# A change to a kernel

A Trainium2 kernel in raw Bass. Each change is traced through the code before it is run; then its result is given, and at the end why.

## The inputs

The reference program's inputs, by name, type and shape:

~~~text
x: float32 [2, 512, 128]
ctx_768: float32 [2, 154, 96]
mask_1x1xSxS2_bk0: bool [1, 1, 512, 154]
L0_xattn_ln_gamma: float32 [128]
L0_xattn_ln_beta: float32 [128]
L0_xattn_Wq: float32 [128, 1024]
L0_xattn_Wkv: float32 [96, 2048]
L0_xattn_Wo: float32 [1024, 128]
L0_xattn_bo: float32 [128]
L0_ffn_gate_w: float32 [8, 128]
L0_ffn_up_w: float32 [8, 128, 128]
L0_ffn_up_b: float32 [8, 128]
L0_ffn_down_w: float32 [8, 128, 128]
L0_ffn_down_b: float32 [8, 128]
L0_ffn_sh_up_w: float32 [128, 128]
L0_ffn_sh_up_b: float32 [128]
L0_ffn_sh_down_w: float32 [128, 128]
L0_ffn_sh_down_b: float32 [128]
L1_xattn_Wq: float32 [128, 512]
L1_xattn_Wk: float32 [96, 512]
L1_xattn_Wv: float32 [96, 512]
L1_xattn_Wo: float32 [512, 128]
L1_xattn_bo: float32 [128]
L1_ffn_Wq: float32 [128, 128]
L1_ffn_Wk: float32 [128, 128]
L1_ffn_Wv: float32 [128, 128]
L1_ffn_Wo: float32 [128, 128]
L1_ffn_g1: float32 [128]
L1_ffn_b1: float32 [128]
L1_ffn_g2: float32 [128]
L1_ffn_b2: float32 [128]
L1_ffn_Wg: float32 [128, 8]
L1_ffn_W1: float32 [8, 128, 64]
L1_ffn_W2: float32 [8, 64, 128]
~~~

## The kernel

This version passes the check below. Parts that the changes do not touch are left out, as marked.

~~~python
import struct
from contextlib import ExitStack
import concourse.bass as bass
from concourse import mybir
F32 = mybir.dt.float32
BF16 = mybir.dt.bfloat16
U32 = mybir.dt.uint32
ALU = mybir.AluOpType
ACT = mybir.ActivationFunctionType
AX = mybir.AxisListType
P = 128
EPS = 1e-5
MINUS_ONES = struct.unpack("<f", bytes([0x80, 0xBF] * 2))[0]
BLOCKED = -float(2.0 ** 100)
LARGEST = float(2.0 ** 127)
def build(nc, t, out):
    B, S, D = t["x"].shape
    _, T, C = t["ctx_768"].shape
    QT = S // P
    R = T - P
    STRIP = 32
    G4 = 4
    DH = 64
    H0 = t["L0_xattn_Wq"].shape[1] // DH
    H1 = t["L1_xattn_Wq"].shape[1] // DH
    E = t["L0_ffn_up_w"].shape[0]
    HS, DS = 16, 8
    XSCALE = float(DH) ** -0.5
    SSCALE = float(DS) ** -0.5
    EH = t["L1_ffn_W1"].shape[2]
    TP = P + STRIP
    assert (B, S, D, DH, QT) == (2, 512, 128, 64, 4) and R <= STRIP and HS * DS == D and 2 * EH == P
    assert C <= P
    ctx = ExitStack()
    with ctx:
        def sb(name, shape, dt=F32):
            return ctx.enter_context(nc.sbuf_tensor(name, shape, dt))
        def sem(name):
            return ctx.enter_context(nc.semaphore(name))
        class Room:
            def __init__(self, tensor):
                self.tensor, self.used = tensor, 0
            def take(self, n, dt=F32):
                v = self.tensor[:, self.used:self.used + n]
                self.used += n
                return v if dt is F32 else v.bitcast(dt)
        NPT = 16
        R1 = sb("R1", [P, 2 * (E + 1), S])
        PT = R1[:, 0:NPT, :]
        PSLOTS = 8
        prob = sb("prob", [P, PSLOTS, G4 * TP])
        turned = sb("turned", [P, 3, S])
        rests = sb("rests", [P, 2, S])
        late = prob[:, :, :].rearrange("p i k -> p (i k)")
        x = sb("x", [P, B, QT, D])
        OT = late[:, 0:2 * S].rearrange("p (c s) -> p c s", s=S)
# ... lines 57 to 71 left out
        ctxr = turned[0:STRIP, 2, B * C:2 * B * C].rearrange("p (b c) -> p b c", b=B)
        ctxT = sb("ctxT", [C, B, TP])
        masku = sb("masku", [P, QT, T], mybir.dt.uint8)
        maskb = sb("maskb", [P, QT, T])
        Wqk = sb("Wqk", [P, 2, D])
        allow = sb("allow", [P, QT, 2])
        class Layer:
            pass
        upw = sb("upw", [P, E + 1, P])
        dnw = sb("dnw", [P, E + 1, D])
        xa = []
        for n, H in enumerate((H0, H1)):
            a = Layer()
            a.n, a.H, a.G, a.C2 = n, H, H // G4, H // 2
            words = H * DH + H // 2 * D + H // 2 * B * T + B * a.G * (G4 + 1) * D
            if n == 0:
                words += H // 2 * B * TP
                words = max(words, (B + 3 + 2 + B * HS // 4 + B * HS // 4) * S + B * QT * HS * STRIP)
            a.words = words
            a.space = sb(f"space{n}", [P, words])
            m = Room(a.space)
            a.Wk = sb(f"Wk{n}", [P, H * DH])
            a.Wv = sb(f"Wv{n}", [P, H * DH])
            a.Wq = m.take(H * DH)
            a.Wo = m.take(H // 2 * D).rearrange("p (c d) -> p c d", d=D)
            a.KT = m.take(H // 2 * B * T).rearrange("p (c b k) -> p c b k", c=H // 2, b=B)
            a.VO = m.take(B * a.G * (G4 + 1) * D).rearrange("p (b g k d) -> p b g k d", b=B, g=a.G, d=D)
            if n == 0:
                VT = m.take(H // 2 * B * TP).rearrange("p (c b k) -> p c b k", c=H // 2, b=B)
            step = E + 1 if n == 0 else H // 2
            a.QT = [R1[:, step * b:step * b + H // 2, :] for b in range(B)]
            a.tiles = [(b, q, g) for b in range(B) for q in range(QT) for g in range(a.G)]
            a.t0 = B * QT * (H0 // G4) * n
            a.r0 = B * QT * n
            xa.append(a)
        tiles = [(a, t) for a in xa for t in range(len(a.tiles))]
        def hidden(n, b):
            if n == 0:
                return R1[:, (E + 1) * b:(E + 1) * (b + 1), :]
            return xa[1].space[:, E // 2 * S * b:E // 2 * S * (b + 1)].rearrange("p (c s) -> p c s", s=S)
        mx = sb("mx", [P, 2, QT, G4])
        nm = sb("nm", [P, 4, G4])
# ... lines 114 to 140 left out
        m = Room(xa[0].space)
        y = m.take(B * QT * D).rearrange("p (b q d) -> p b q d", b=B, q=QT)
        qk = [[m.take(S // 2, BF16) for _ in range(3)] for _ in range(2)]
        qkr = m.take(2 * S).rearrange("p (i s) -> p i s", i=2)
        stackq = [m.take(HS // 2 * S // 2, BF16).rearrange("p (c s) -> p c s", s=S) for _ in range(B)]
        stackk = [m.take(HS // 2 * S // 2, BF16).rearrange("p (c s) -> p c s", s=S) for _ in range(B)]
        TERMS = 6 * DS
        wide_v = QT * HS * STRIP
        m.used = xa[0].words - B * wide_v
        VS = [m.take(wide_v) for _ in range(B)]
        VS = [v.rearrange("p (q h d) -> p q h d", q=QT, h=HS) for v in VS]
        m = Room(late)
        m.used = 2 * S
        OS = m.take(2 * S).rearrange("p (i s) -> p i s", i=2)
        On = m.take(QT * HS * DS).rearrange("p (q h d) -> p q h d", q=QT, h=HS)
        zs = sb("zs", [P, 2, QT, G4])
        scratch = nc.dram_tensor("parts_scratch", [B, 2, 6, P, S], BF16).ap()
        pS = [ctx.enter_context(nc.psum_tensor(f"pS{i}", [P, 1024], F32)) for i in range(2)]
        pT = [ctx.enter_context(nc.psum_tensor(f"pT{i}", [P, 512], F32)) for i in range(2)]
        pC = [ctx.enter_context(nc.psum_tensor(f"pC{i}", [P, 512], F32)) for i in range(2)]
        BANK = {f"{r}{i}": b[i] for r, b in (("S", pS), ("T", pT), ("C", pC)) for i in range(2)}
        FULL = {n: sem(f"{n}_full") for n in BANK}
        FREE = {n: sem(f"{n}_free") for n in BANK}
        RING = {"S": ("S0", "S1"), "T": ("T0", "T1"), "C": ("C0", "C1"), "W": ("T0", "T1", "C1"), "A": ("C0",),
# ... lines 165 to 168 left out
        W = {k: sem(f"ld_{k}") for k in ("x0", "x1", "ctx", "rows", "first", "mask", "Wq0", "Wk0", "Wv0", "Wo0", "bo",
# ... lines 170 to 199 left out
        p_used = sem("p_used")
        stored = sem("stored")
        chain = {e: sem(f"{e}_chain") for e in ("dve", "act", "pool")}
        links = dict.fromkeys(chain, 0)
        block = ctx.enter_context(nc.Block())
        units = [(b, g) for b in range(B) for g in range(HS // G4)]
        PAIRS = [[(2, 1)] * QT] + [[(1, 1)] * QT] * 3 + [[(1, 1), (1, 1), (1, 0), (1, 0)], [(1, 1)] * QT,
                                                         [(1, 0), (1, 0), (0, 0), (0, 0)], [(0, 0)] * QT]
        PARKS = (3, 4)
        TERM_ROWS = (((0, slice(0, 3)), (1, slice(3, 5)), (2, slice(5, 6))),
                     ((0, slice(0, 4, 3)), (0, slice(5, 6)), (1, slice(1, 5, 3)), (2, slice(2, 3))))
        STACK_PARTS = ((0, slice(0, 2)), (0, slice(2, 8)), (1, slice(0, 4)), (1, slice(4, 8)))
        def filled(eng, key):
            bank, turn = at[key]
            eng.wait_ge(FULL[bank], turn + 1)
            return BANK[bank]
        def freed(key):
            return FREE[at[key][0]]
        def taken(eng, key):
            eng.wait_ge(freed(key), at[key][1] + 1)
        def link(eng, name, ins):
            links[name] += 1
            ins.then_inc(chain[name], 1)
            eng.wait_ge(chain[name], links[name])
        CHUNK = (0, P, 3 * P, 4 * P)
        PIECES = ((0, 0, 0, 0, slice(0, 128)), (1, 1, 1, 0, slice(32, 160)),
                  (0, 0, 1, 0, slice(128, 160)), (1, 0, 0, 0, slice(64, 160)),
                  (0, 1, 1, 32, slice(0, 32)), (1, 1, 0, 96, slice(0, 32)),
                  (0, 1, 1, 64, slice(32, 96)), (1, 0, 2, 64, slice(0, 64)),
                  (0, 1, 2, 0, slice(96, 160)))
        @block.tensor
        def _(pe):
            mm = nc.tensor.matmul
            tr = nc.tensor.transpose
            def claim(ring, key):
                bank = RING[ring][uses[ring] % len(RING[ring])]
                assert key not in at, key
                at[key] = (bank, turns[bank])
                if turns[bank]:
                    pe.wait_ge(FREE[bank], turns[bank])
                uses[ring] += 1
                turns[bank] += 1
                return BANK[bank]
            def warm(ring, count):
                bank = RING[ring][uses[ring] % len(RING[ring])]
                if turns[bank]:
                    pe.wait_ge(FREE[bank], turns[bank])
                for _ in range(count):
                    mm(BANK[bank][:, 0:S].rearrange("p (q k) -> p q k", q=QT), identb[:, :],
                       identb[:, :].unsqueeze(1).broadcast_to([P, QT, P]), start=True, stop=True)
            def full(key):
                return FULL[at[key][0]]
            def xt(stage, b, ring="C"):
                pe.wait_ge(xh_ready, stage * B + b + 1)
                ps = claim(ring, ("xT", stage, b))
                for q in range(QT):
                    last = tr(ps[:, q * P:(q + 1) * P], xh[:, b, q, :], ident[:, :])
                last.then_inc(full(("xT", stage, b)), 1)
            def context():
                pe.wait_ge(W["ctx"], 32)
                ps = claim("K", "ctxT")
                for b in range(B):
                    tr(ps[0:C, b * T:b * T + P], ctxm[:, b, :], ident[:, :])
                    last = tr(ps[0:C, b * T + P:(b + 1) * T], ctxr[0:R, b, :], ident[0:R, 0:R])
                last.then_inc(full("ctxT"), 1)
            def first_columns():
                pe.wait_ge(W["first"], 32)
                ps = claim("K", "cols0")
                tr(ps[:, 0:2], rows[0:2, :], ident[0:2, 0:2]).then_inc(full("cols0"), 1)
            def columns():
                pe.wait_ge(W["rows"], 16 * 6)
                ps = claim("T", "cols")
                tr(ps[:, 0:15], rows[0:15, :], ident[0:15, 0:15]).then_inc(full("cols"), 1)
                pe.wait_ge(W["gate"], 16)
                ps = claim("T", "gateT")
                tr(ps[:, 0:E], gwr[:, :], ident[0:E, 0:E]).then_inc(full("gateT"), 1)
            def context_rows(a, what, cs, ring):
# ... lines 277 to 282 left out
                if (what, n, cs[0]) == ("k", 0, 4):
                    pe.wait_ge(W["Wk0b"], 16)
                keys = T if what == "k" else TP
                for c in cs:
                    ps = claim(ring, (what + "T", n, c))
                    mm(ps[:, 0:B * keys].rearrange("p (b k) -> p b k", b=B), w[0:C, c * P:(c + 1) * P],
                       ctxT[:, :, 0:keys], start=True, stop=True).then_inc(full((what + "T", n, c)), 1)
            def folded_values(a, b, g):
                n = a.n
                if (b, g) == (0, 0):
                    pe.wait_ge(W[f"Wo{n}"], 16)
                for c in (2 * g, 2 * g + 1):
                    taken(pe, ("vT", n, c))
                ps = claim("S", ("vo", n, b, g))
                for i, j, k, o, keys in PIECES:
                    r, c = slice(DH * i, DH * (i + 1)), 2 * g + j
                    last = mm(ps[o:o + keys.stop - keys.start, 512 * i + D * k:512 * i + D * (k + 1)],
                              VT[r, c, b, keys], a.Wo[r, c, :], start=True, stop=True, skip_group_check=True)
                last.then_inc(full(("vo", n, b, g)), 1)
            def query(a, b, c, ring="T"):
                n = a.n
                if b == 0 and c == 0:
                    pe.wait_ge(W[f"Wq{n}"], 16)
                if (n, b, c) == (0, 0, 4):
                    pe.wait_ge(W["Wq0b"], 16)
                if c == 0:
                    taken(pe, ("xT", 2 * n, b))
                ps = claim(ring, ("q", n, b, c))
                mm(ps[:, :], a.Wq[:, c * P:(c + 1) * P], xT[:, b, :],
                   start=True, stop=True).then_inc(full(("q", n, b, c)), 1)
            def scores(a, t):
                n = a.n
# ... lines 315 to 321 left out
                for j in range(2):
                    for i in range(2):
                        r, c = slice(DH * i, DH * (i + 1)), 2 * g + j
                        last = mm(ps[:, 512 * i + T * j:512 * i + T * (j + 1)], a.QT[b][r, c, q * P:(q + 1) * P],
                                  a.KT[r, c, b, :], start=True, stop=True, skip_group_check=True)
                last.then_inc(full(("s", n, t)), 1)
            def turn(a, t):
                n, k = a.n, a.t0 + t
                pe.wait_ge(p_ready, k + 1)
                ps = claim("T", ("pt", n, t))
                for j in range(G4):
                    last = tr(ps[:, j * P:(j + 1) * P], prob[:, k % PSLOTS, CHUNK[j]:CHUNK[j] + P], ident[:, :])
                last.then_inc(full(("pt", n, t)), 1)
            def turn_rests(a, row):
                n = a.n
                ps = claim("T", ("pr", n, row))
                for g in range(a.G):
                    k = a.t0 + a.G * row + g
                    if n == 0 and row == 0 and g == 0:
                        pe.wait_ge(pads_ready, 1)
                    last = tr(ps[:, g * P:(g + 1) * P], prob[:, k % PSLOTS, 2 * P:3 * P], ident[:, :])
                last.then_inc(full(("pr", n, row)), 1)
            def values(a, t):
# ... lines 345 to 352 left out
                for j in range(G4):
                    last = mm(ps[:, 0:D], turned[:, k % 3, j * P:(j + 1) * P], a.VO[:, b, g, j, :],
                              start=(g == 0 and j == 0), stop=False, skip_group_check=True)
                last.then_inc(v_used, 1)
            def values_rests(a, row):
                n = a.n
                b = row // QT
                taken(pe, ("pr", n, row))
                ps = BANK[at[("o", n, row)][0]]
                for g in range(a.G):
                    last = mm(ps[:, 0:D], rests[:, (a.r0 + row) % 2, g * P:(g + 1) * P],
                              a.VO[:, b, g, G4, :], start=False, stop=(g == a.G - 1), skip_group_check=True)
                last.then_inc(full(("o", n, row)), 1)
            def step(a, t):
                if t + 2 < len(a.tiles):
                    scores(a, t + 2)
                turn(a, t)
                if t:
                    values(a, t - 1)
                    if t % a.G == 0:
                        values_rests(a, t // a.G - 1)
                if t % a.G == a.G - 1:
                    turn_rests(a, t // a.G)
            def last_step(a):
                values(a, len(a.tiles) - 1)
                values_rests(a, B * QT - 1)
# ... lines 379 to 436 left out
            def gate(n, b, ring="C"):
                taken(pe, ("xT", 1 + 3 * n, b))
                if n == 0:
                    taken(pe, "gateT")
                else:
                    pe.wait_ge(W["Wg"], 16)
                ps = claim(ring, ("gate", n, b))
                for q in range(QT):
                    last = mm(ps[:, q * E:(q + 1) * E], xT[:, b, q * P:(q + 1) * P],
                              gateT[:, :] if n == 0 else Wg[:, :], start=True, stop=True)
                last.then_inc(full(("gate", n, b)), 1)
            def up0(b, k):
                if k == 0:
                    pe.wait_ge(W["upw"], 32)
                ps = claim("S", ("up", 0, b, k))
                for i, e in enumerate(range(2 * k, min(2 * k + 2, E + 1))):
                    last = mm(ps[:, S * i:S * (i + 1)], upw[:, e, :], xT[:, b, :], start=True, stop=True)
                last.then_inc(full(("up", 0, b, k)), 1)
            def up1(b, e):
                if e == 0:
                    pe.wait_ge(W["W1"], 16)
                ps = claim("S", ("up", 1, b, e))
                for i in range(2):
                    w = W1[:, 4 * e + 2 * i:4 * e + 2 * i + 2, :].rearrange("p e h -> p (e h)")
                    last = mm(ps[:, S * i:S * (i + 1)], w, xT[:, b, :], start=True, stop=True)
                last.then_inc(full(("up", 1, b, e)), 1)
            def weight_rows(n, b, ring="C"):
                pe.wait_ge(cparts_ready, B * n + b + 1)
                ps = claim(ring, ("cT", n, b))
                for q in range(QT):
                    last = tr(ps[0:3 * E, q * 64:(q + 1) * 64].bitcast(BF16),
                              cparts[:, b, q, :, :].rearrange("p a e -> p (a e)"), identb[:, :])
                last.then_inc(full(("cT", n, b)), 1)
                if n == 0:
                    ps = claim("C", ("combT", b))
                    for q in range(QT):
                        last = tr(ps[0:E, q * P:(q + 1) * P], comb[:, b, q, :], ident[:, :])
                    last.then_inc(full(("combT", b)), 1)
# ... lines 475 to 580 left out
            def queries_keys(b):
                pe.wait_ge(W["Ws"], 64)
                pe.wait_ge(wqk_ready, 2)
                taken(pe, ("xT", 3, b))
                ps = claim("S", ("qk", b))
                for i in range(2):
                    last = mm(ps[:, S * i:S * (i + 1)], Wqk[:, i, :], xT[:, b, :], start=True, stop=True)
                last.then_inc(full(("qk", b)), 1)
            def value_rows(b):
                ps = claim("T", ("vs", b))
                for q in range(QT):
                    last = mm(ps[:, q * D:(q + 1) * D], xT[:, b, q * P:(q + 1) * P], Ws[:, 2, :],
                              start=True, stop=True)
                last.then_inc(full(("vs", b)), 1)
# ... lines 595 to 609 left out
            def self_attention():
                uu, G = units, HS // G4
                def values(u, kt, half):
                    b, g = uu[u]
                    pv, w = BANK[at[("spv", u)][0]], slice(S // 2 * half, S // 2 * (half + 1))
                    if not half:
                        taken(pe, ("sst", u, kt, G4 - 1))
                    for j in range(G4):
                        last = mm(pv[STRIP * j:STRIP * (j + 1), w], VS[b][:, kt, G4 * g + j, :],
                                  PT[:, 4 * kt + j, w], start=(kt == 0 and half == 0),
                                  stop=(kt == QT - 1 and half == 1), skip_group_check=True)
                    if half:
                        last.then_inc(full(("spv", u)) if kt == QT - 1 else p_used, 1)
                def maxima(u):
                    pe.wait_ge(mp_ready, u + 1)
                    ps = claim("W", ("smT", u))
                    for q in range(QT):
                        last = tr(ps[0:8, q * 64:(q + 1) * 64].bitcast(BF16),
                                  mparts[:, u % 2, q, :, :].rearrange("p a h -> p (a h)"), identb[:, :])
                    last.then_inc(full(("smT", u)), 1)
                def back(u):
                    taken(pe, ("spv", u))
                    ps = claim("S", ("sO", u))
                    for q in range(QT):
                        last = tr(ps[:, q * P:(q + 1) * P], OS[:, u % 2, q * P:(q + 1) * P], ident[:, :])
                    last.then_inc(full(("sO", u)), 1)
                def row_outT(b):
                    taken(pe, ("sO", b * G + G - 1))
                    ps = claim("W", ("onT", b))
                    for q in range(QT):
                        last = tr(ps[:, q * P:(q + 1) * P], On[:, q, :, :].rearrange("p h d -> p (h d)"), ident[:, :])
                    last.then_inc(full(("onT", b)), 1)
                def row_project(b):
                    taken(pe, ("onT", b))
                    ps = claim("S", ("sproj", b))
                    for q in range(QT):
                        last = mm(ps[:, q * D:(q + 1) * D], OT[:, b, q * P:(q + 1) * P], Ws[:, 3, :],
                                  start=True, stop=True)
                    last.then_inc(full(("sproj", b)), 1)
# ... lines 649 to 661 left out
                for u in range(len(uu)):
# ... lines 663 to 666 left out
                    for kt in range(QT):
                        for j in range(G4):
                            c, r = (G4 * g + j) // 2, slice(64 * (j % 2), 64 * (j % 2) + TERMS + 2)
                            ps = claim("W", ("sst", u, kt, j))
                            mm(ps[:, :], stackk[b][r, c, kt * P:(kt + 1) * P], stackq[b][r, c, :],
                               start=True, stop=True).then_inc(full(("sst", u, kt, j)), 1)
                            if j == 1:
                                for _ in range(PAIRS[u][kt][0]):
# ... lines 675 to 722 left out
        def _(act):
            A = nc.scalar
            cp = A.copy
            def xt(stage, b):
                ps = filled(act, ("xT", stage, b))
                if stage in (0, 3, 4):
                    c = {0: 0, 3: 2, 4: 4}[stage]
                    if (stage, b) == (0, 0):
                        taken(act, "cols0")
                    A.activation(xT[:, b, :], ps[:, :], ACT.Identity, bias=cols[:, c + 1:c + 2],
                                 scale=cols[:, c:c + 1]).then_inc(freed(("xT", stage, b)), 1)
                else:
                    cp(xT[:, b, :], ps[:, :]).then_inc(freed(("xT", stage, b)), 1)
            def context_rows(a, what, cs):
                for c in cs:
                    ps = filled(act, (what + "T", a.n, c))
                    if what == "k":
                        last = cp(a.KT[:, c, :, :].rearrange("p b k -> p (b k)"), ps[:, 0:B * T])
                    else:
                        last = cp(VT[:, c, :, :].rearrange("p b k -> p (b k)"), ps[:, 0:B * TP])
                    last.then_inc(freed((what + "T", a.n, c)), 1)
            def folded_values(a, b, g):
                ps = filled(act, ("vo", a.n, b, g))
                cp(a.VO[:, b, g, 0:G4, :].rearrange("p (i j) d -> p i j d", i=2),
                   ps[:, :].rearrange("p (i j d) -> p i j d", i=2, d=D)[:, :, 0:2, :])
                for i in range(2):
                    r = slice(DH * i, DH * (i + 1))
                    last = cp(a.VO[r, b, g, G4, :], ps[r, 512 * i + 2 * D:512 * i + 3 * D])
                last.then_inc(freed(("vo", a.n, b, g)), 1)
            def query(a, b, c):
                ps = filled(act, ("q", a.n, b, c))
                A.activation(a.QT[b][:, c, :], ps[:, :], ACT.Copy, scale=XSCALE).then_inc(freed(("q", a.n, b, c)), 1)
            def rounding(b, k):
                for i in range(2):
                    if k == 0:
                        src = filled(act, ("qk", b))[:, S * i:S * (i + 1)]
                        if b:
                            act.wait_ge(parked[i], 16 * PARKS[i])
                    else:
                        taken(act, ("qk", b))
                        src = qkr[:, i, :]
                    cp(qk[i][k], src).then_inc(rounded[i], 1)
            def value_rows(b):
                ps = filled(act, ("vs", b))
                act.wait_ge(vpads_ready, b + 1)
                cp(VS[b][:, :, :, 0:DS], ps[:, :].rearrange("p (q h d) -> p q h d", q=QT, h=HS))\
                    .then_inc(freed(("vs", b)), 1)
            def exponentials(a, t):
# ... lines 771 to 778 left out
                for j in range(G4):
                    p = prob[:, k % PSLOTS, j * TP:j * TP + T]
                    if n == 0:
                        last = A.activation(p, p, ACT.Exp, bias=nm[:, k % 4, j:j + 1], scale=-1.0,
# ... lines 783 to 788 left out
            def copy_turned(a, t):
                n, k = a.n, a.t0 + t
                ps = filled(act, ("pt", n, t))
                if k >= 3:
                    act.wait_ge(v_used, k - 2)
                cp(turned[:, k % 3, :], ps[:, :]).then_inc(freed(("pt", n, t)), 1)
            def step(a, t):
                copy_turned(a, t)
                if t + 2 < len(a.tiles):
                    exponentials(a, t + 2)
            def columns():
                ps = filled(act, "cols")
                cp(cols[:, 2:15], ps[:, 2:15]).then_inc(freed("cols"), 1)
                ps = filled(act, "gateT")
                cp(gateT[:, :], ps[:, 0:E]).then_inc(freed("gateT"), 1)
            def cross0():
                a = xa[0]
# ... lines 806 to 856 left out
            def gate(n, b):
                act.wait_ge(lg_ready, B * n + b + 1)
                A.activation(ex[:, b, :, :], ex[:, b, :, :], ACT.Exp).then_inc(ex_ready, 1)
            def up0(b, k):
                ps = filled(act, ("up", 0, b, k))
                if b == 0 and k == 0:
                    taken(act, "cols")
                for i, e in enumerate(range(2 * k, min(2 * k + 2, E + 1))):
                    last = A.activation(hidden(0, b)[:, e, :], ps[:, S * i:S * (i + 1)], ACT.Silu,
                                        bias=cols[:, 6 + e:7 + e])
                last.then_inc(freed(("up", 0, b, k)), 1)
            def up1(b, e):
                ps = filled(act, ("up", 1, b, e))
                A.activation(hidden(1, b)[:, 2 * e:2 * e + 2, :].rearrange("p e s -> p (e s)"), ps[:, :],
                             ACT.Relu).then_inc(freed(("up", 1, b, e)), 1)
            def weight_rows(n, b):
                ps = filled(act, ("cT", n, b))
                cp(cT[:, b, :], ps[0:3 * E, 0:256].bitcast(BF16)).then_inc(freed(("cT", n, b)), 1)
                if n == 0:
                    ps = filled(act, ("combT", b))
                    cp(combT[:, b, :], ps[0:E, :]).then_inc(freed(("combT", b)), 1)
            def ffn0():
                for k in range(2, E // 2 + 1):
# ... lines 880 to 891 left out
            def ffn1_first(u, kt):
                u -= len(units) - 2
                if (u, kt) == (0, 1):
                    xt(4, 0)
                if (u, kt) == (0, 3):
                    gate(1, 0)
                    up1(0, 0)
                if (u, kt) == (1, 0):
                    up1(0, 1)
                if (u, kt) == (1, 1):
                    weight_rows(1, 0)
            def ffn1_last():
                xt(4, 1)
                gate(1, 1)
                for e in range(2):
                    up1(1, e)
                weight_rows(1, 1)
            def self_attention():
                uu, G = units, HS // G4
                def maxima(u):
                    ps = filled(act, ("smT", u))
                    if u >= 2:
                        act.wait_ge(mrow_ready, 16 * 4 * (u - 1))
                    cp(mT[:, u % 2, :], ps[0:8, 0:256].bitcast(BF16)).then_inc(freed(("smT", u)), 1)
                def back(u):
                    ps = filled(act, ("spv", u))
                    cp(OS[:, u % 2, :], ps[:, :]).then_inc(freed(("spv", u)), 1)
                def row_outT(b):
                    ps = filled(act, ("onT", b))
                    cp(OT[:, b, :], ps[:, :]).then_inc(freed(("onT", b)), 1)
                maxima(0)
                xt(3, 1)
# ... lines 924 to 949 left out
            act.dma_start(ctxr[0:R, :, :], t["ctx_768"][:, P:T, :].rearrange("b k c -> k b c")).then_inc(W["ctx"], 16)
            half = H0 * DH // 2
            act.dma_start(xa[0].Wk[0:C, 0:half], t["L0_xattn_Wkv"][:, 0:half]).then_inc(W["Wk0"], 16)
            act.dma_start(xa[0].Wq[:, 0:half], t["L0_xattn_Wq"][:, 0:half]).then_inc(W["Wq0"], 16)
            act.dma_start(xa[0].Wk[0:C, half:2 * half], t["L0_xattn_Wkv"][:, half:2 * half]).then_inc(W["Wk0b"], 16)
            act.dma_start(xa[0].Wq[:, half:2 * half], t["L0_xattn_Wq"][:, half:2 * half]).then_inc(W["Wq0b"], 16)
            ps = filled(act, "ctxT")
            cp(ctxT[:, :, 0:T], ps[0:C, 0:B * T].rearrange("c (b k) -> c b k", b=B)).then_inc(freed("ctxT"), 1)
            context_rows(xa[0], "k", (0,))
            ps = filled(act, "cols0")
            cp(cols[:, 0:2], ps[:, 0:2]).then_inc(freed("cols0"), 1)
            xt(0, 0)
            context_rows(xa[0], "k", (2,))
# ... lines 963 to 968 left out
        def _(dve):
            V = nc.vector
            tt = V.tensor_tensor
            def seq(ins):
                link(dve, "dve", ins)
            def statistics(stage, b):
                src = y if stage == 4 else x
                if stage == 0:
                    dve.wait_ge(W[f"x{b}"], 16)
                for q in range(QT):
                    ins = V.bn_stats(stats[:, b, q, :], src[:, b, q, :])
                seq(ins)
                for q in range(QT):
                    ins = V.bn_aggr(mv[:, b, q, :], stats[:, b, q, :])
                ins.then_inc(stats_ready, 1)
            def normalise(stage, b):
                src = y if stage == 4 else x
                dve.wait_ge(rstd_ready, B * stage + b + 1)
                r = r2 if stage in (0, 3) else rstd
                for q in range(QT):
                    ins = V.tensor_scalar(xh[:, b, q, :], src[:, b, q, :], mv[:, b, q, 0:1], r[:, b, q:q + 1],
                                          ALU.subtract, ALU.mult)
                ins.then_inc(xh_ready, 1)
            def carried(b):
                dve.wait_ge(carry_ready, b + 1)
                for q in range(QT):
                    ins = V.tensor_scalar(y[:, b, q, :], x[:, b, q, :], mv[:, b, q, 0:1], rstd[:, b, q:q + 1],
                                          ALU.subtract, ALU.mult)
                ins.then_inc(y_ready, 1)
            def context_rows(a, what, cs):
                for c in cs:
                    ps = filled(dve, (what + "T", a.n, c))
                    if what == "k":
                        ins = V.tensor_copy(a.KT[:, c, :, :].rearrange("p b k -> p (b k)"), ps[:, 0:B * T])
                    else:
                        ins = V.tensor_copy(VT[:, c, :, :].rearrange("p b k -> p (b k)"), ps[:, 0:B * TP])
                    ins.then_inc(freed((what + "T", a.n, c)), 1)
            def folded_values(a, b, g):
                ps = filled(dve, ("vo", a.n, b, g))
                V.tensor_copy(a.VO[:, b, g, 0:G4, :].rearrange("p (i j) d -> p i j d", i=2),
                              ps[:, :].rearrange("p (i j d) -> p i j d", i=2, d=D)[:, :, 0:2, :])
                for i in range(2):
                    r = slice(DH * i, DH * (i + 1))
                    ins = V.tensor_copy(a.VO[r, b, g, G4, :], ps[r, 512 * i + 2 * D:512 * i + 3 * D])
                ins.then_inc(freed(("vo", a.n, b, g)), 1)
            def query(a, b, c):
                ps = filled(dve, ("q", a.n, b, c))
                V.tensor_scalar(a.QT[b][:, c, :], ps[:, :], XSCALE, None, ALU.mult)\
                    .then_inc(freed(("q", a.n, b, c)), 1)
            def remainders(b):
                ps = filled(dve, ("qk", b))
                for i in range(2):
                    dve.wait_ge(rounded[i], 2 * b + 1)
                    last = tt(qkr[:, i, :], ps[:, S * i:S * (i + 1)], qk[i][0], ALU.subtract)
                last.then_inc(freed(("qk", b)), 1)
            def third_parts(b):
                taken(dve, ("qk", b))
                for i in range(2):
                    dve.wait_ge(rounded[i], 2 * b + 2)
                    if b:
                        dve.wait_ge(parked[i], 16 * PARKS[i])
                    last = tt(qk[i][2], qkr[:, i, :], qk[i][1], ALU.subtract)
                    last.then_inc(thirds[i], 1)
            def masked(a, t):
                b, q, g = a.tiles[t]
                ps = filled(dve, ("s", 0, t))
                if t >= PSLOTS:
                    filled(dve, ("pr", 0, (t - PSLOTS) // a.G))
                if t == 0:
                    dve.wait_ge(mask_ready, 1)
                for j in range(G4):
                    c = 512 * (j // 2) + T * (j % 2)
                    last = V.tensor_tensor_reduce(prob[:, t % PSLOTS, j * TP:j * TP + T], ps[:, c:c + T], maskb[:, q, :],
                                                  -1.0, LARGEST, ALU.add, ALU.min, nm[:, t % 4, j:j + 1])
                last.then_inc(freed(("s", 0, t)), 1)
            def maxima(a, t):
                n, k = a.n, a.t0 + t
                if n == 0:
                    masked(a, t)
                    return
                ps = filled(dve, ("s", n, t))
                V.tensor_reduce(nm[:, k % 4, :], ps[:, :].rearrange("p (i k) -> p i k", i=2)[:, :, 0:2 * T].rearrange(
                    "p i (j k) -> p i j k", j=2), AX.X, ALU.max, negate=True).then_inc(nm_ready, 1)
            def divide(a, t):
                n, k = a.n, a.t0 + t
                if n == 0:
                    dve.wait_ge(e_ready, t + 1)
                else:
                    taken(dve, ("s", n, t))
                seq(V.reciprocal(rz[:, k % 4, :], z[:, k % 4, :]))
                o = prob[:, k % PSLOTS, :].rearrange("p (j k) -> p j k", j=G4)[:, :, 0:T]
                tt(o, o, rz[:, k % 4, :].unsqueeze(2).broadcast_to([P, G4, T]), ALU.mult).then_inc(p_ready, 1)
            def copy_rests(a, row):
                n = a.n
                ps = filled(dve, ("pr", n, row))
                V.tensor_copy(rests[:, (a.r0 + row) % 2, 0:a.G * P], ps[:, 0:a.G * P])\
                    .then_inc(freed(("pr", n, row)), 1)
            def row_sum(a, row):
                n, b, q = a.n, row // QT, row % QT
                if q == 0:
                    dve.wait_ge(xb_ready, B * 2 * n + b + 1)
                ps = filled(dve, ("o", n, row))
                tt(x[:, b, q, :], ps[:, 0:D], x[:, b, q, :], ALU.add).then_inc(freed(("o", n, row)), 1)
                taken(dve, ("o", n, row))
                seq(V.bn_stats(stats[:, b, q, :], x[:, b, q, :]))
                ins = V.bn_aggr(mv[:, b, q, :], stats[:, b, q, :])
                if q == QT - 1:
                    ins.then_inc(stats_ready, 1)
            def step(a, t):
                if t + 2 < len(a.tiles):
                    maxima(a, t + 2)
                if t + 1 < len(a.tiles):
                    divide(a, t + 1)
                if t and t % a.G == 0:
                    row_sum(a, t // a.G - 1)
                if t % a.G == a.G - 1:
                    copy_rests(a, t // a.G)
# ... lines 1086 to 1147 left out
            def logits(n, b):
                l = lg[:, b, :, :]
                ps = filled(dve, ("gate", n, b))
                V.tensor_copy(l.rearrange("p q e -> p (q e)"), ps[:, 0:QT * E]).then_inc(freed(("gate", n, b)), 1)
                taken(dve, ("gate", n, b))
                seq(V.tensor_reduce(g1[:, b, :, 0], l, AX.X, ALU.max))
                tt(ex[:, b, :, :], l, g1[:, b, :, 0:1].broadcast_to([P, QT, E]), ALU.subtract).then_inc(lg_ready, 1)
# ... lines 1155 to 1190 left out
            def weights(n, b, e):
                ps = filled(dve, ("cb", n, b, e))
                if e == 0:
                    ups = E // 2 + 1 if n == 0 else 2
                    taken(dve, ("up", n, b, ups - 1))
                    taken(dve, ("up", n, b, ups - 2))
                h = hidden(n, b)[:, e, :] if n == 0 else \
                    hidden(n, b)[:, 2 * e:2 * e + 2, :].rearrange("p e s -> p (e s)")
                tt(h, h, ps[:, :], ALU.mult).then_inc(freed(("cb", n, b, e)), 1)
            def downs(n, b):
                dve.wait_ge(xb_ready, B * (1 + 2 * n) + b + 1)
                ps = filled(dve, ("dn", n, b))
                row = x[:, b, :, :].rearrange("p q d -> p (q d)")
                tt(row, row, ps[:, 0:S], ALU.add).then_inc(freed(("dn", n, b)), 1)
# ... lines 1205 to 1227 left out
            def ffn1_first(u, kt):
                u -= len(units) - 2
                if (u, kt) == (0, 2):
                    logits(1, 0)
                if (u, kt) == (0, 3):
                    gate(1, 0)
                if u == 1 and kt >= 2:
                    weights(1, 0, kt - 2)
            def ffn1_last():
                logits(1, 1)
                gate(1, 1)
                for e in range(2):
                    weights(1, 1, e)
                downs(1, 1)
            pairs = iter([(u, k) for u in range(len(units)) for k in range(8)])
            def pair_maxima(count):
                for _ in range(count):
                    u, k = next(pairs, (None, None))
                    if u is None:
                        return
                    ps = filled(dve, ("ss", u, k))
                    j = 2 * (k % 2)
                    V.tensor_reduce(mx[:, u % 2, k // 2, j:j + 2], ps[:, :].rearrange("p (i k) -> p i k", i=2),
                                    AX.X, ALU.max).then_inc(freed(("ss", u, k)), 1)
            def self_attention():
                uu, G = units, HS // G4
                def back(u):
                    b, g = uu[u]
                    ps = filled(dve, ("sO", u))
                    v = ps[:, 0:S].rearrange("p (q j d) -> p q j d", q=QT, j=G4)
                    z = zs[:, u % 2, :, :]
                    seq(V.reciprocal(z, v[:, :, :, DS]))
                    tt(On[:, :, G4 * g:G4 * (g + 1), :], v[:, :, :, 0:DS],
                       z.unsqueeze(3).broadcast_to([P, QT, G4, DS]), ALU.mult).then_inc(freed(("sO", u)), 1)
                def row_project(b):
                    ps = filled(dve, ("sproj", b))
                    row = y[:, b, :, :].rearrange("p q d -> p (q d)")
                    tt(row, ps[:, 0:S], row, ALU.add).then_inc(freed(("sproj", b)), 1)
                    taken(dve, ("sproj", b))
                    statistics(4, b)
# ... lines 1268 to 1307 left out
        def _(pool):
            G = nc.gpsimd
            def seq(ins):
                link(pool, "pool", ins)
            for m in (ident, identb):
                seq(G.memset(m[:, :], 0.0))
# ... lines 1314 to 1319 left out
            def norm(stage, b):
                pool.wait_ge(stats_ready, B * stage + b + 1)
                half = mhalf[:, 0:QT]
                if stage in (0, 3):
                    seq(G.tensor_scalar(v2[:, b, :], mv[:, b, :, 1], EPS, EPS, ALU.add, ALU.mult))
                    seq(G.tensor_tensor(v2[:, b, :], v2[:, b, :], mv[:, b, :, 1], ALU.add))
                    G.tensor_tensor(r2[:, b, :], v2[:, b, :], half, ALU.pow).then_inc(rstd_ready, 1)
                    pool.wait_ge(rstd_ready, B * stage + b + 1)
                if stage:
                    seq(G.tensor_scalar(ve[:, b, :], mv[:, b, :, 1], EPS, None, ALU.add))
                    G.tensor_tensor(rstd[:, b, :], ve[:, b, :], half, ALU.pow)\
                        .then_inc(carry_ready if stage == 3 else rstd_ready, 1)
            def add_bias(stage, b):
                pool.wait_ge(xh_ready, B * stage + b + 1)
                if stage == 0 and b == 0:
                    pool.wait_ge(W["bo"], 48)
                o = x[:, b, :, :]
                if stage == 0:
                    pool.wait_ge(allow_ready, 1)
                    seq(G.tensor_tensor(o, o, allow[:, :, 1].unsqueeze(2).broadcast_to([P, QT, D]), ALU.add))
                G.tensor_tensor(o, o, bo[:, stage, :].unsqueeze(1).broadcast_to([P, QT, D]), ALU.add)\
                    .then_inc(xb_ready, 1)
            def expert_selections():
                for c in range(H0 // 2 - 4, H0 // 2):
                    taken(pool, ("kT", 0, c))
                seq(G.memset(selc[:, :, :], 0.0))
                for part in range(3):
                    seq(G.affine_select(out=selc[:, :, :], in_=selc[:, :, :], compare_op=ALU.not_equal, fill=1.0,
                                        base=-E * part, pattern=[[-1, E], [0, P]], channel_multiplier=1))
                seq(G.iota(iotai[:, :], pattern=[[1, E]], base=0, channel_multiplier=0))
                G.tensor_copy(iota[:, :], iotai[:, :]).then_inc(consts, 1)
                pool.wait_ge(consts, 1)
            seq(G.memset(ctxT[:, :, T:TP], 0.0))
            norm(0, 0)
            G.memset(prob[:, :, :].rearrange("p i (j k) -> p i j k", j=G4)[:, :, :, T:TP], 0.0).then_inc(pads_ready, 1)
            add_bias(0, 0)
            norm(0, 1)
            pool.wait_ge(rstd_ready, B)
            add_bias(0, 1)
            pool.wait_ge(xb_ready, B)
            expert_selections()
            pool.wait_ge(W["Ws"], 64)
            for i in range(2):
                G.tensor_copy(Wqk[:, i, :].rearrange("p (d par c) -> p c par d", d=DS, par=2),
                              Ws[:, i, :].rearrange("p (c par d) -> p c par d", par=2, d=DS)).then_inc(wqk_ready, 1)
                pool.wait_ge(wqk_ready, i + 1)
# ... lines 1366 to 1380 left out
            for b in range(B):
                r = slice(32, 64)
                seq(G.memset(stackk[b][r, :, :].bitcast(F32), MINUS_ONES))
                r = slice(96, 128)
                G.memset(stackk[b][r, :, :].bitcast(F32), MINUS_ONES).then_inc(kpads_ready, 1)
                pool.wait_ge(kpads_ready, b + 1)
            def parts(u):
                taken(pool, ("ss", u, 7))
                m, r = mx[:, u % 2, :, :], mr[:, u % 2, :, :]
                hi, lo = (mparts[:, u % 2, :, a, :] for a in range(2))
                seq(G.tensor_copy(hi, m))
                seq(G.tensor_tensor(r, m, hi, ALU.subtract))
                G.tensor_copy(lo, r).then_inc(mp_ready, 1)
# ... lines 1394 to 1408 left out
        def _(sp):
            def load(dst, src, name):
                sp.dma_start(dst, src).then_inc(W[name], 16)
            def row(v):
                return v.rearrange("(a d) -> a d", a=1)
            load(x[:, 0, :, :], t["x"][0].rearrange("(q p) d -> p q d", p=P), "x0")
            for i, k in enumerate(("L0_xattn_ln_gamma", "L0_xattn_ln_beta")):
                load(rows[i:i + 1, :], row(t[k]), "first")
            load(masku[:, :, :], t["mask_1x1xSxS2_bk0"][0, 0].rearrange("(q p) k -> p q k", p=P), "mask")
            load(xa[0].Wv[0:C, :], t["L0_xattn_Wkv"][:, H0 * DH:2 * H0 * DH], "Wv0")
            load(xa[0].Wo[:, :, :], t["L0_xattn_Wo"].rearrange("(c p) d -> p c d", p=P), "Wo0")
            load(bo[:, 0, :], t["L0_xattn_bo"].partition_broadcast(P), "bo")
            load(x[:, 1, :, :], t["x"][1].rearrange("(q p) d -> p q d", p=P), "x1")
# ... lines 1422 to 1435 left out
            load(dnb[:, :], t["L0_ffn_down_b"], "dnw")
            load(xa[1].Wo[:, :, :], t["L1_xattn_Wo"].rearrange("(c p) d -> p c d", p=P), "Wo1")
            for i, k in enumerate(("Wq", "Wk", "Wv", "Wo")):
                load(Ws[:, i, :], t[f"L1_ffn_{k}"], "Ws")
            load(Wg[:, :], t["L1_ffn_Wg"], "Wg")
            load(W1[:, :, :], t["L1_ffn_W1"].rearrange("e d h -> d e h"), "W1")
            load(W2[:, :, :], t["L1_ffn_W2"].rearrange("(c i) h d -> (i h) c d", i=2), "W2")
            def park(b):
                for i in range(2):
                    for j, to in TERM_ROWS[i]:
                        sp.wait_ge(rounded[i] if j < 2 else thirds[i], (2 * b + j if j < 2 else b) + 1)
                        dst = scratch[b, i, to].rearrange("r p s -> p r s")
                        src = qk[i][j].unsqueeze(1).broadcast_to([P, dst.shape[1], S])
                        sp.dma_start(dst, src).then_inc(parked[i], 16)
            def load_stacks(k):
                b, cs = STACK_PARTS[k]
                for i in range(2):
                    sp.wait_ge(parked[i], 16 * PARKS[i] * (b + 1))
                    if i == 1:
                        sp.wait_ge(kpads_ready, b + 1)
                    for par in range(2):
                        src = scratch[b, i].rearrange("r (d e c) s -> e (r d) c s", d=DS, e=2)[par]
                        rows_ = slice(64 * par, 64 * par + TERMS)
                        dst = (stackq, stackk)[i][b][rows_, cs, :]
                        sp.dma_start(dst, src[:, cs, :]).then_inc(stacked[k], 16)
            def fill_maxima(u):
                b, g = units[u]
                taken(sp, ("smT", u))
                for part in range(2):
                    for pair in range(2):
                        m0 = G4 * part + 2 * pair
                        sp.dma_start(stackq[b][48 + part:P:64, 2 * g + pair, :], mT[m0:m0 + 2, u % 2, :])\
                            .then_inc(mrow_ready, 16)
# ... lines 1469 to 1483 left out
_INS = ["x", "ctx_768", "mask_1x1xSxS2_bk0", "L0_xattn_ln_gamma", "L0_xattn_ln_beta", "L0_xattn_Wq",
# ... lines 1485 to 1489 left out
def kernel(**inputs):
# ... lines 1491 to 1496 left out
    for name in _INS:
        a = _np.ascontiguousarray(inputs[name])
        arrays[f"in_{name}_dram"] = a
        aps[name] = nc.dram_tensor(f"in_{name}_dram", a.shape, _mybir.dt.from_np(a.dtype),
                                   kind="ExternalInput").ap()
    shape = inputs["x"].shape
    out = nc.dram_tensor("out_0_dram", shape, _mybir.dt.float32, kind="ExternalOutput").ap()
# ... lines 1504 to 1507 left out
~~~

## The check

Each version is built for the chip and then run in the instruction-level simulator with its race detector on. The run must end, and the outputs must be finite and agree with the reference within bounds. A version can fail by a data race, a semaphore race, a deadlock, NaN or inf, wrong values, a read of memory that it has not written, or a refusal by the build. The simulator fills memory that was never written with NaN and refuses most reads of bytes that still belong to an earlier tile.

## Change 1, to the kernel above

~~~diff
--- before.py
+++ after.py
@@ -29,6 +29,7 @@
     SSCALE = float(DS) ** -0.5
     EH = t["L1_ffn_W1"].shape[2]
     TP = P + STRIP
+    VG = 2 * B * TP + 64
     assert (B, S, D, DH, QT) == (2, 512, 128, 64, 4) and R <= STRIP and HS * DS == D and 2 * EH == P
     assert C <= P
     ctx = ExitStack()
@@ -85,7 +86,7 @@
             a.n, a.H, a.G, a.C2 = n, H, H // G4, H // 2
             words = H * DH + H // 2 * D + H // 2 * B * T + B * a.G * (G4 + 1) * D
             if n == 0:
-                words += H // 2 * B * TP
+                words += H // 4 * VG + 64
                 words = max(words, (B + 3 + 2 + B * HS // 4 + B * HS // 4) * S + B * QT * HS * STRIP)
             a.words = words
             a.space = sb(f"space{n}", [P, words])
@@ -97,7 +98,8 @@
             a.KT = m.take(H // 2 * B * T).rearrange("p (c b k) -> p c b k", c=H // 2, b=B)
             a.VO = m.take(B * a.G * (G4 + 1) * D).rearrange("p (b g k d) -> p b g k d", b=B, g=a.G, d=D)
             if n == 0:
-                VT = m.take(H // 2 * B * TP).rearrange("p (c b k) -> p c b k", c=H // 2, b=B)
+                VT = m.take(H // 4 * VG + 64)
+                VTG = VT[:, 64:].rearrange("p (g w) -> p g w", w=VG)
             step = E + 1 if n == 0 else H // 2
             a.QT = [R1[:, step * b:step * b + H // 2, :] for b in range(B)]
             a.tiles = [(b, q, g) for b in range(B) for q in range(QT) for g in range(a.G)]
@@ -209,6 +211,8 @@
         TERM_ROWS = (((0, slice(0, 3)), (1, slice(3, 5)), (2, slice(5, 6))),
                      ((0, slice(0, 4, 3)), (0, slice(5, 6)), (1, slice(1, 5, 3)), (2, slice(2, 3))))
         STACK_PARTS = ((0, slice(0, 2)), (0, slice(2, 8)), (1, slice(0, 4)), (1, slice(4, 8)))
+        def value_store(c):
+            return VTG[:, c // 2, 0:2 * B * TP].rearrange("p (b j k) -> p b j k", b=B, j=2)[:, :, c % 2, :]
         def filled(eng, key):
             bank, turn = at[key]
             eng.wait_ge(FULL[bank], turn + 1)
@@ -222,11 +226,9 @@
             ins.then_inc(chain[name], 1)
             eng.wait_ge(chain[name], links[name])
         CHUNK = (0, P, 3 * P, 4 * P)
-        PIECES = ((0, 0, 0, 0, slice(0, 128)), (1, 1, 1, 0, slice(32, 160)),
-                  (0, 0, 1, 0, slice(128, 160)), (1, 0, 0, 0, slice(64, 160)),
-                  (0, 1, 1, 32, slice(0, 32)), (1, 1, 0, 96, slice(0, 32)),
-                  (0, 1, 1, 64, slice(32, 96)), (1, 0, 2, 64, slice(0, 64)),
-                  (0, 1, 2, 0, slice(96, 160)))
+        PIECES = ((0, 0, 0, 0), (1, 0, 0, 64), (0, 1, 1, -32), (1, 1, 1, 32),
+                  (0, 0, 2, 128), (1, 1, 2, -96), (0, 1, 3, 96), (1, 0, 3, -64))
+        FIXES = ((0, 3, slice(0, 64), G4), (1, 3, slice(64, P), G4), (0, 2, slice(0, 32), 1), (1, 2, slice(96, P), 2))
         @block.tensor
         def _(pe):
             mm = nc.tensor.matmul
@@ -294,10 +296,11 @@
                 for c in (2 * g, 2 * g + 1):
                     taken(pe, ("vT", n, c))
                 ps = claim("S", ("vo", n, b, g))
-                for i, j, k, o, keys in PIECES:
+                for i, j, k, first in PIECES:
                     r, c = slice(DH * i, DH * (i + 1)), 2 * g + j
-                    last = mm(ps[o:o + keys.stop - keys.start, 512 * i + D * k:512 * i + D * (k + 1)],
-                              VT[r, c, b, keys], a.Wo[r, c, :], start=True, stop=True, skip_group_check=True)
+                    o = 64 + VG * g + TP * (2 * b + j) + first
+                    last = mm(ps[:, 512 * i + D * k:512 * i + D * (k + 1)], VT[r, o:o + P], a.Wo[r, c, :],
+                              start=True, stop=True, skip_group_check=True)
                 last.then_inc(full(("vo", n, b, g)), 1)
             def query(a, b, c, ring="T"):
                 n = a.n
@@ -739,15 +742,17 @@
                     if what == "k":
                         last = cp(a.KT[:, c, :, :].rearrange("p b k -> p (b k)"), ps[:, 0:B * T])
                     else:
-                        last = cp(VT[:, c, :, :].rearrange("p b k -> p (b k)"), ps[:, 0:B * TP])
+                        last = cp(value_store(c), ps[:, 0:B * TP].rearrange("p (b k) -> p b k", b=B))
                     last.then_inc(freed((what + "T", a.n, c)), 1)
             def folded_values(a, b, g):
                 ps = filled(act, ("vo", a.n, b, g))
                 cp(a.VO[:, b, g, 0:G4, :].rearrange("p (i j) d -> p i j d", i=2),
-                   ps[:, :].rearrange("p (i j d) -> p i j d", i=2, d=D)[:, :, 0:2, :])
-                for i in range(2):
-                    r = slice(DH * i, DH * (i + 1))
-                    last = cp(a.VO[r, b, g, G4, :], ps[r, 512 * i + 2 * D:512 * i + 3 * D])
+                   ps[:, :].rearrange("p (i j d) -> p i j d", i=2, d=D)[:, :, 0:2, :]).then_inc(chain["act"], 1)
+                links["act"] += 1
+                for i, k, r, to in FIXES:
+                    if to == 1:
+                        act.wait_ge(chain["act"], links["act"])
+                    last = cp(a.VO[r, b, g, to, :], ps[r, 512 * i + D * k:512 * i + D * (k + 1)])
                 last.then_inc(freed(("vo", a.n, b, g)), 1)
             def query(a, b, c):
                 ps = filled(act, ("q", a.n, b, c))
@@ -1001,15 +1006,17 @@
                     if what == "k":
                         ins = V.tensor_copy(a.KT[:, c, :, :].rearrange("p b k -> p (b k)"), ps[:, 0:B * T])
                     else:
-                        ins = V.tensor_copy(VT[:, c, :, :].rearrange("p b k -> p (b k)"), ps[:, 0:B * TP])
+                        ins = V.tensor_copy(value_store(c), ps[:, 0:B * TP].rearrange("p (b k) -> p b k", b=B))
                     ins.then_inc(freed((what + "T", a.n, c)), 1)
             def folded_values(a, b, g):
                 ps = filled(dve, ("vo", a.n, b, g))
                 V.tensor_copy(a.VO[:, b, g, 0:G4, :].rearrange("p (i j) d -> p i j d", i=2),
-                              ps[:, :].rearrange("p (i j d) -> p i j d", i=2, d=D)[:, :, 0:2, :])
-                for i in range(2):
-                    r = slice(DH * i, DH * (i + 1))
-                    ins = V.tensor_copy(a.VO[r, b, g, G4, :], ps[r, 512 * i + 2 * D:512 * i + 3 * D])
+                              ps[:, :].rearrange("p (i j d) -> p i j d", i=2, d=D)[:, :, 0:2, :]).then_inc(chain["dve"], 1)
+                links["dve"] += 1
+                for i, k, r, to in FIXES:
+                    if to == 1:
+                        dve.wait_ge(chain["dve"], links["dve"])
+                    ins = V.tensor_copy(a.VO[r, b, g, to, :], ps[r, 512 * i + D * k:512 * i + D * (k + 1)])
                 ins.then_inc(freed(("vo", a.n, b, g)), 1)
             def query(a, b, c):
                 ps = filled(dve, ("q", a.n, b, c))
@@ -1350,6 +1357,8 @@
                 G.tensor_copy(iota[:, :], iotai[:, :]).then_inc(consts, 1)
                 pool.wait_ge(consts, 1)
             seq(G.memset(ctxT[:, :, T:TP], 0.0))
+            seq(G.memset(VT[:, 0:64], 0.0))
+            seq(G.memset(VTG[:, :, 2 * B * TP:], 0.0))
             norm(0, 0)
             G.memset(prob[:, :, :].rearrange("p i (j k) -> p i j k", j=G4)[:, :, :, T:TP], 0.0).then_inc(pads_ready, 1)
             add_bias(0, 0)
~~~

### Trace

1. The hunks, in order.
 - VG = 2·2·160 + 64 = 704 words, a group pitch.
 - The `words` term for VT becomes `H // 4 * VG + 64`.
 - VT becomes flat `[P, H//4*704 + 64]`. `VTG` views it past the first 64 words as (g, 704).
 - `value_store(c)` is a [P, B, TP] view for chunk c.
 - PIECES shrinks to eight full-width windows, and FIXES lists four corrections.
 - The PE's `folded_values` reads `VT[r, o:o + P]` and writes all 128 partitions of `ps`, slots k = 0..3.
 - ACT: the vT copy goes to `value_store`; `folded_values` gains a `chain["act"]` increment and a wait.
 - DVE: the same with `chain["dve"]`.
 - Pool: two `seq` memsets of the guards.

2. Does VT still fit? `query` tests c == 4 and two halves of Wq0 are loaded, which suggests more than four chunks; take H0 = 16 and T at most 160. Wq 1024, Wo 1024, KT at most 2560, VO 2·4·5·128 = 5120, total 9728. Old VT is 2560, giving 12288; new VT is 4·704 + 64 = 2880, giving 12608. The other arm of the `max` is 23·512 + 4096 = 15872. The tensor does not grow, and VT stays inside it.

3. Does the longer VT meet a later tenant it did not meet before? y, qk, qkr, stackq and stackk end at 1024 + 1536 + 1024 + 4096 + 4096 = 11776. VS starts at 15872 − 4096 = 11776. Old VT (9728 to 12288) already overlapped stackk[1] and VS[0]; new VT ends at 12608, still inside VS[0] (to 13824). With T = 129 the old end is 11792, which still touches VS[0] with the last chunk. So reuse already had to come after the last group's reads. The pool's waits before its VS fill are left out; the set of tenants is unchanged.

4. Are the window contents right? The base is 64 + 704g + 160(2b + j), plus `first`.
 - (0,0,0,0): keys 0..127, as before.
 - (1,1,1,32): keys 32..159, as before.
 - (1,0,0,64): rows 0..95 are keys 64..159; rows 96..127 are j = 1's keys 0..31 multiplied by chunk j = 0 of Wo, which is wrong. It lands in VO index 2.
 - (0,1,1,−32): rows 32..127 are keys 0..95, equal to the two old pieces at o = 32 and 64; rows 0..31 are wrong. It lands in VO index 1.

5. Do the fixes mend exactly those rows? (0,2,0:32,1) takes piece (0,0,2,128), whose rows 0..31 are j = 0 keys 128..159: the old (0,0,1,0,128:160). (1,2,96:128,2) takes (1,1,2,−96), whose rows 96..127 are j = 1 keys 0..31: the old (1,1,0,96,0:32). (0,3,0:64,G4) takes keys 96..159 of j = 1 and (1,3,64:128,G4) takes keys 0..63 of j = 0, matching the two old slot-2 pieces. All 640 used rows are reproduced.

6. Do the windows stay in bounds? The lowest is g = 0, b = 0, (1,0,3,−64): o = 0, reading the front guard 0..63. For g = 1 it reads 704..767, which is group 0's tail guard. The highest in a group is b = 1, (0,1,3,96): 480 + 96 + 128 = 704 relative, ending exactly at the tail guard. For b = 0 the same piece ends at 384, inside b = 1's rows.

7. Is every read word written? `value_store(7)` is group 3, j = 1, both b, 160 keys each; chunks 2g and 2g+1 cover 0..639. One vT copy writes both b, and the PE takes both chunks before the matmuls, so the b = 0 window that enters b = 1 is covered. The matmul for vT covers TP columns of ctxT with its zero pad. Guards come from `G.memset(VT[:, 0:64], 0.0)` and `VTG[:, :, 2 * B * TP:]`.

8. Is the guard memset ordered before the PE read, although no wait was added there? The pool's `seq` waits for each memset before `norm(0, 0)`, whose result increments `rstd_ready`. DVE `normalise` waits on that, then increments `xh_ready`; the PE's `xt(0, 0)` waits on it. ACT's printed sequence does key chunk 0, then `xt(0, 0)`, then key chunk 2. A folded value needs vT copies; the order in the PE's cross0 is left out, but the printed front places xT of layer 0 at the head. The edge exists wherever vo follows xt(0,0) there.

9. Layer 1 uses VT too. Could its vT copy overwrite a window being read? The new windows stay in group g and constant guards. One vT copy always replaced both batches, so it already had to follow vo for b = 1. The Trainium skill (tensor engine page) states that matmuls start and complete in program order, so a vT fill issued after vo also implies vo's reads ended. The guards are never overwritten by `value_store`.

10. PSUM: `ps` is 1024 fp32, two banks. i = 0 (rows 0..63) writes only columns 0..511 and i = 1 only 512..1023, so two row tiles never share a bank; k = 3 ends at 512 exactly. Each piece has `start=True` and its own columns. The Trainium skill (PSUM page) says such a start clears bits, not data, so finished neighbours survive.

11. Is the double write of VO safe? The main copy writes slots 0..3 and increments the chain. Fixes one and two write slot 4, disjoint. At the third, `to == 1`, the engine waits for `links`, so both overlapping fixes follow the completed copy. `links` rises by one per increment, and the next `link` continues from that number; every increment is awaited before the function returns, so counts stay single-valued. Pool's extra `seq` calls use Pool's own counter. `freed` rides on the fourth fix, on an in-order queue.

12. Legality: the stationary operand is [64, 128] and the moving operand is [64, 128], both starting at partition 0 or 64. The fixes start at partitions 0, 64 and 96, with the same rows in source and destination. Pool touches SBUF only. The value copies have three dimensions, [P, 2, 160], on both sides. Nothing is refused here.

13. Weighing. No fault follows from the printed lines. The riskiest new access is the guard read at o = 0; `seq(G.memset(VT[:, 0:64], 0.0))` before `norm(0, 0)` closes it through rstd_ready and xh_ready, subject to the unseen order in cross0. The VO overwrite is closed by the chain wait. The forecast is a pass.

Verdict before the run: it passes the check (chance of passing: 88 in 100).

### Result

The version passed the check. It also gave the right result on a Trainium2 chip.

## Why change 1 passed

A near version failed with a data race:

~~~text
RaceCondition: Single-core race (core 0)
WRITE(space0) without proper synchronization with prior op WRITE(space0) which is DVE instruction #39, but this WRITE is only synchronized with DVE instructions through #36.
Prior Instruction I-3665 : DVE TensorCopy wait:S[S0_full]>=2 out=[dt.float32@space0_set+4512:[[15872, 128], [1, 512]]] in=[dt.float32@pS0_set:[[1024, 128], [512, 2], [1, 256]]] 
Current Instruction I-3668 : DVE TensorCopy out=[dt.float32@space0_set+4640:[[15872, 32], [1, 128]]] in=[dt.float32@pS0_set+256:[[1024, 32], [1, 128]]] 
~~~

From that version to this one:

~~~diff
--- before.py
+++ after.py
@@ -748,6 +748,9 @@
                 ps = filled(act, ("vo", a.n, b, g))
                 cp(a.VO[:, b, g, 0:G4, :].rearrange("p (i j) d -> p i j d", i=2),
-                   ps[:, :].rearrange("p (i j d) -> p i j d", i=2, d=D)[:, :, 0:2, :])
+                   ps[:, :].rearrange("p (i j d) -> p i j d", i=2, d=D)[:, :, 0:2, :]).then_inc(chain["act"], 1)
+                links["act"] += 1
                 for i, k, r, to in FIXES:
+                    if to == 1:
+                        act.wait_ge(chain["act"], links["act"])
                     last = cp(a.VO[r, b, g, to, :], ps[r, 512 * i + D * k:512 * i + D * (k + 1)])
                 last.then_inc(freed(("vo", a.n, b, g)), 1)
@@ -1009,6 +1012,9 @@
                 ps = filled(dve, ("vo", a.n, b, g))
                 V.tensor_copy(a.VO[:, b, g, 0:G4, :].rearrange("p (i j) d -> p i j d", i=2),
-                              ps[:, :].rearrange("p (i j d) -> p i j d", i=2, d=D)[:, :, 0:2, :])
+                              ps[:, :].rearrange("p (i j d) -> p i j d", i=2, d=D)[:, :, 0:2, :]).then_inc(chain["dve"], 1)
+                links["dve"] += 1
                 for i, k, r, to in FIXES:
+                    if to == 1:
+                        dve.wait_ge(chain["dve"], links["dve"])
                     ins = V.tensor_copy(a.VO[r, b, g, to, :], ps[r, 512 * i + D * k:512 * i + D * (k + 1)])
                 ins.then_inc(freed(("vo", a.n, b, g)), 1)
~~~

The easiest place to break is the new double write in `folded_values`. The main copy fills slots 0 to 3 of `a.VO`, with wrong rows in slot 1 (0..31) and slot 2 (96..127). The third and fourth `FIXES` then overwrite those rows from the same engine.

In the near version nothing on DVE ordered the two writes. The message names the pair. I-3665 writes 512 words from `space0_set+4512`. I-3668 writes 32 rows of 128 words from +4640, which is slot 1, read from `pS0_set+256`, the k = 2 columns: the fix `(0, 2, slice(0, 32), 1)`. It was synchronised only through DVE #36, while the earlier write is #39.

Here the main copy increments `chain["dve"]`, and `dve.wait_ge(chain["dve"], links["dve"])` stands before the fix with `to == 1`. The fourth fix follows the same wait. The first two fixes write slot `G4`, which the main copy does not touch. ACT has the same pair of lines; no run shows it racing without them.

The deciding rule is the message's: on DVE, a write over an earlier write needs synchronisation even though both are on one engine. The Vector engine page measures only a same-engine read-after-write as stale, and no chip run of the near version is shown.

The trace in hindsight. The forecast was right. Step 11 decided it: it found the overlap of the fixes with slots 0 to 3 and closed it with the chain wait. Step 13 ranked the guard read above this write, but the near run shows the write was the place that broke.

The recounts hold: 12608 words at most against 15872, 640 rows, window ends at 704 and 384.

Step 2's 16 heads was an inference; the printed pitch 15872 and offset 4512 agree with it. Steps 3 and 8 rested partly on left-out lines, the pool's VS fill and the order in cross0. The simulator run found no race there, and the chip gave the right result.

To carry over. When a bulk copy is followed by corrections that overwrite part of its output on the same engine, check for a completion wait between the copy and the first overlapping correction, and check that every later overlapping one falls behind it.
